# A change to a kernel

A Trainium2 kernel in raw Bass. Each change is traced through the code before it is run; then its result is given, and at the end why.

## The inputs

The reference program's inputs, by name, type and shape:

~~~text
x: float32 [64, 128, 128]
ctx_1024: float32 [64, 120, 128]
L0_xattn_Wq: float32 [128, 128]
L0_xattn_bq: float32 [128]
L0_xattn_Wk: float32 [128, 128]
L0_xattn_bk: float32 [128]
L0_xattn_Wv: float32 [128, 128]
L0_xattn_bv: float32 [128]
L0_ffn_router_w: float32 [8, 128]
L0_ffn_actor_w1: float32 [50, 128]
L0_ffn_actor_b1: float32 [50]
L0_ffn_actor_w2: float32 [6, 50]
L0_ffn_actor_b2: float32 [6]
L0_ffn_gate_w: float32 [8, 336, 128]
L0_ffn_up_w: float32 [8, 336, 128]
L0_ffn_down_w: float32 [8, 128, 336]
~~~

## The kernel

This version passes the check below. Parts that the changes do not touch are left out, as marked.

~~~python
from contextlib import ExitStack
import numpy as np
import concourse.bass as bass
from concourse import mybir
F32 = mybir.dt.float32
F16 = mybir.dt.float16
U32 = mybir.dt.uint32
ALU = mybir.AluOpType
ACT = mybir.ActivationFunctionType
AX = mybir.AxisListType
P = 128
BATCHES, CTX = 64, 120
BB = 4
NT = BB * P
NC = BB * CTX
BLOCKS = BATCHES // BB
EXPERTS, HIDDEN = 8, 336
ROWS = P // EXPERTS
TILES = HIDDEN // ROWS
ACTOR, KMAX = 50, 6
EPS = 1e-5
GELU_C, GELU_A = 0.7978845608028654, 0.044715
SCALE = float(P) ** -0.5
G_BANKS, U_BANKS = 2, 3
RING, HRING = 3, 6
DOWN_LAG = 4
PAIR = 2 * TILES
W_TOP = 256.0
H_SCALE = 2.0 ** -7
S_SCALE = 256.0
LO_PARTS_OF_TILE = {1: 7, 9: 8}
ROUTE_STEPS = 16
ROUTE0_SLOT = BLOCKS + 1
PART = TILES // 3
WEIGHT_PARTS = ((0, 0), (1, 0), (0, 1), (1, 1), (0, 2), (1, 2), (2, 0), (2, 1), (2, 2))
GATE_UP_PARTS = 6
HI_PARTS_OF_SLOT = {BLOCKS - 2: (0, 1), BLOCKS - 1: (1, 2), BLOCKS: (2, 4), BLOCKS + 1: (4, 6), BLOCKS + 2: (6, 9)}
LO_PARTS_OF_SLOT = {BLOCKS: (0, 2), BLOCKS + 1: (2, 4), BLOCKS + 2: (4, 7)}
def program(nc, x, ctx_t, consts, consts16, gate_t, up_t, down_t, out):
    x_blocks = x.rearrange("(t b p) d -> t p b d", b=BB, p=P)
    out_blocks = out.rearrange("(t b p) d -> t p b d", b=BB, p=P)
    ctx_blocks = ctx_t.rearrange("p (t n) -> t p n", n=NC)
    with ExitStack() as stack:
        def sb(name, shape, dt=F32):
            return stack.enter_context(nc.sbuf_tensor(name, shape, dt))
        def sem(name):
            return stack.enter_context(nc.semaphore(name))
        bank = [stack.enter_context(nc.psum_tensor(f"bank{k}", [P, 512], F32)) for k in range(8)]
        consts_sb = sb("consts_sb", [P, consts.shape[1]])
        start = 0
        def const(width, rows=P):
            nonlocal start
            start += width
            return consts_sb[0:rows, start - width:start]
# ... lines 55 to 78 left out
        x2_all = sb("x2_all", [P, BLOCKS, BB, P])
        xn_hi = sb("xn_hi", [P, BLOCKS, NT], F16)
        xn_lo = sb("xn_lo", [P, BLOCKS, NT], F16)
        route_exp = sb("route_exp", [P, BLOCKS, BB, EXPERTS])
        actor_log = sb("actor_log", [P, BLOCKS, BB, KMAX])
        x_in = [sb(f"x_in{k}", [P, BB, P]) for k in range(2)]
        ctx_in = [sb(f"ctx_in{k}", [P, NC]) for k in range(2)]
        stats1 = sb("stats1", [P, BB, 6])
        mv1 = [sb(f"mv1_{k}", [P, BB, 2]) for k in range(2)]
        ve1 = sb("ve1", [P, BB])
        rstd1 = sb("rstd1", [P, BB])
        xn_nat = [sb(f"xn_nat{k}", [P, BB, P]) for k in range(2)]
# ... lines 91 to 93 left out
        v_sb = [sb(f"v_sb{k}", [CTX, BB * P]) for k in range(2)]
        neg_max = [sb(f"neg_max{k}", [P, BB]) for k in range(2)]
        probs = sb("probs", [P, BB, CTX])
        sums = [sb(f"sums{k}", [P, BB]) for k in range(2)]
        inv_sum = sb("inv_sum", [P, BB])
        probs_t = sb("probs_t", [CTX, BB * P])
        stats2 = sb("stats2", [P, BB, 6])
        mv2 = [sb(f"mv2_{k}", [P, BB, 2]) for k in range(2)]
        ve2 = sb("ve2", [P, BB])
        rstd2 = [sb(f"rstd2_{k}", [P, BB]) for k in range(2)]
        xn2_nat = [sb(f"xn2_nat{k}", [P, BB, P]) for k in range(2)]
        xn2_t = sb("xn2_t", [P, NT])
        route_max = sb("route_max", [P, BB])
        a_sb = [sb(f"a_sb{k}", [ACTOR, NT]) for k in range(2)]
        shared = [sb(f"shared{k}", [P, NT]) for k in range(5)]
        a_sq, a_poly, a_arg, a_tanh, a_gelu2 = (buf[0:ACTOR, :] for buf in shared)
# ... lines 110 to 135 left out
        x_loaded = [sem(f"x_loaded{k}") for k in range(2)]
# ... lines 137 to 145 left out
        ln1_stats, ln1_mv, ln1_ve, ln1_rstd, xn_ready, xb_ready = (
            sem(n) for n in ("ln1_stats", "ln1_mv", "ln1_ve", "ln1_rstd", "xn_ready", "xb_ready"))
        t1_done, xnt_ready, kp_done, kt_ready, vp_done, v_ready, qp_done, qt_ready = (
            sem(n) for n in ("t1_done", "xnt_ready", "kp_done", "kt_ready", "vp_done", "v_ready", "qp_done",
                             "qt_ready"))
        e_done, max_ready, exp_done, pt_done, ptt_ready, o_done, inv_ready, x2_ready = (
            sem(n) for n in ("e_done", "max_ready", "exp_done", "pt_done", "ptt_ready", "o_done", "inv_ready",
                             "x2_ready"))
        ln2_stats, ln2_mv, ln2_ve, ln2_rstd, xn2_ready, t2_done, xn2t_ready, hi_ready, lo_ready = (
            sem(n) for n in ("ln2_stats", "ln2_mv", "ln2_ve", "ln2_rstd", "xn2_ready", "t2_done", "xn2t_ready",
                             "hi_ready", "lo_ready"))
        ah_done, a_ready, sq_ready, poly_ready, arg_ready, tanh_ready, gelu_ready, al_done, al_add, al_ready = (
            sem(n) for n in ("ah_done", "a_ready", "sq_ready", "poly_ready", "arg_ready", "tanh_ready",
                             "gelu_ready", "al_done", "al_add", "al_ready"))
        r_done, rmax_ready, rsub_ready, rexp_ready = (
            sem(n) for n in ("r_done", "rmax_ready", "rsub_ready", "rexp_ready"))
# ... lines 162 to 168 left out
        def wait(eng, s, value):
            if not isinstance(value, int) or value > 0:
                eng.wait_ge(s, value)
        def live(slot, lag):
            return not isinstance(slot, int) or 0 <= slot - lag < BLOCKS
        def weight_part(n):
            k, c = WEIGHT_PARTS[n]
            return k, slice(c * PART * P, (c + 1) * PART * P)
        def slots(eng, body):
            for s in range(-1, 4):
                body(s, s % 2)
            with eng.Fori(2, BLOCKS // 2 - 1) as i:
                body(2 * i, 0)
                body(2 * i + 1, 1)
            for s in range(BLOCKS - 2, BLOCKS + 4):
                body(s, s % 2)
        block = stack.enter_context(nc.Block())
        @block.sync
        def _(sp):
            def loads(b, par, n):
                wait(sp, xb_ready, b - 1)
                wait(sp, xn_ready, b - 1)
                sp.dma_start(x_in[par][:], x_blocks[b]).then_inc(x_loaded[par], 16)
                wait(sp, vp_done, b - 1)
                sp.dma_start(ctx_in[par][:], ctx_blocks[b]).then_inc(ctx_loaded[par], 16)
            loads(0, 0, 0)
# ... lines 195 to 207 left out
        def _(pe):
            mm = nc.tensor.matmul
            def upto(s, lag):
                return min(s - lag + 1, BLOCKS) if isinstance(s, int) else s - lag + 1
            def actor_logits(t, to_bank):
                pe.wait_ge(gelu_ready, t + 1)
                for b in range(BB):
                    last = mm(to_bank[:, b * KMAX:(b + 1) * KMAX], a_gelu2[:, b * P:(b + 1) * P], w2_sb,
                              start=True, stop=True)
                last.then_inc(al_done, 1)
            def slot(s, par):
                if live(s, 1):
                    pe.wait_ge(qt_ready, s)
                    wait(pe, exp_done, BB * (s - 1))
                    for b in range(BB):
                        last = mm(bank[4][:, b * CTX:(b + 1) * CTX], q_t[:, b * P:(b + 1) * P],
                                  k_t[:, b * CTX:(b + 1) * CTX], start=True, stop=True)
                    last.then_inc(e_done, 1)
                if live(s, 2):
                    pe.wait_ge(ptt_ready, s - 1)
                    pe.wait_ge(v_ready, s - 1)
                    wait(pe, x2_ready, s - 2)
                    for b in range(BB):
                        last = mm(bank[6][:, b * P:(b + 1) * P], probs_t[:, b * P:(b + 1) * P],
                                  v_sb[par][:, b * P:(b + 1) * P], start=True, stop=True)
                    last.then_inc(o_done, 1)
                if live(s, 0):
                    pe.wait_ge(xn_ready, s + 1)
                    wait(pe, xn2t_ready, s - 3)
                    for b in range(BB):
                        last = nc.tensor.transpose(bank[0][:, b * P:(b + 1) * P], xn_nat[par][:, b, :], ident_sb)
                    last.then_inc(t1_done, 1)
                    pe.wait_ge(ctx_loaded[par], 8 * (s - par) + 16)
                    wait(pe, kt_ready, s)
                    wait(pe, rsub_ready, s - 3)
                    mm(bank[1][:, 0:NC], wk_t, ctx_in[par][:], start=True, stop=True).then_inc(kp_done, 1)
                    wait(pe, v_ready, s)
                    for b in range(BB):
                        last = mm(bank[2][0:CTX, b * P:(b + 1) * P], ctx_in[par][:, b * CTX:(b + 1) * CTX], wv_t,
                                  start=True, stop=True)
                    last.then_inc(vp_done, 1)
                if live(s, 3):
                    pe.wait_ge(xn2_ready, s - 2)
                    wait(pe, xnt_ready, upto(s, 0))
                    for b in range(BB):
                        last = nc.tensor.transpose(bank[0][:, b * P:(b + 1) * P], xn2_nat[1 - par][:, b, :], ident_sb)
                    last.then_inc(t2_done, 1)
                if live(s, 0):
                    pe.wait_ge(xnt_ready, s + 1)
                    wait(pe, qt_ready, s)
                    wait(pe, al_add, s - 4)
                    mm(bank[3][:], wq_t, xn_t[:], start=True, stop=True).then_inc(qp_done, 1)
                if live(s, 1):
                    pe.wait_ge(exp_done, BB * s)
                    wait(pe, ptt_ready, s - 1)
                    for b in range(BB):
                        last = nc.tensor.transpose(bank[5][0:CTX, b * P:(b + 1) * P], probs[:, b, :], ident_sb)
                    last.then_inc(pt_done, 1)
                if live(s, 3):
                    pe.wait_ge(xn2t_ready, s - 2)
                    wait(pe, kt_ready, upto(s, 0))
                    for b in range(BB):
                        last = mm(bank[1][:, NC + b * EXPERTS:NC + (b + 1) * EXPERTS], xn2_t[:, b * P:(b + 1) * P],
                                  router_t, start=True, stop=True)
                    last.then_inc(r_done, 1)
                if live(s, 3):
                    wait(pe, a_ready, s - 3)
                    mm(bank[7][0:ACTOR, :], w1_t, xn2_t[:], start=True, stop=True).then_inc(ah_done, 1)
                if live(s, 4) and live(s, 3):
                    wait(pe, qt_ready, upto(s, 0))
                    actor_logits(s - 4, bank[3])
            pe.wait_ge(consts_in, 16)
            slots(pe, slot)
            def score_transposes(t):
                pe.wait_ge(route_step, ROUTE_STEPS * (t + 1))
                wait(pe, out_ready, t - 2)
                for b in range(BB):
                    last = nc.tensor.transpose(bank[7][0:2 * EXPERTS, :].bitcast(F16)[:, b * P:(b + 1) * P],
                                               score16[:, b, :], ident16_sb)
                last.then_inc(st_done, 1)
            def score_broadcast(t):
                pe.wait_ge(st_ready, t + 1)
                mm(bank[7][:], sel_sb, score_t[:], start=True, stop=True).then_inc(bc_done, 1)
            def result_transposes(t):
                pe.wait_ge(y_ready, t + 1)
                wait(pe, bc_ready, t + 3 if not isinstance(t, int) else min(t + 3, BLOCKS))
                for b in range(BB):
                    last = nc.tensor.transpose(bank[7][:, b * P:(b + 1) * P], y_sb[:, b * P:(b + 1) * P], ident_sb)
                last.then_inc(yt_done, 1)
            def split_product(dst, w, tile, hi, lo, start, stop):
                cols = slice(tile * P, (tile + 1) * P)
                mm(dst, w_hi[w][:, cols], lo, start=start, stop=False)
                mm(dst, w_lo[w][:, cols], hi, start=False, stop=False)
                return mm(dst, w_hi[w][:, cols], hi, start=False, stop=stop)
            def down(i, p):
                j, par = p % TILES, (p // TILES) % 2
                tile = PAIR * i + p
                pe.wait_ge(hid_lo_ready, tile + 1)
                if j == 0:
                    wait(pe, y_ready, 2 * i + par - 1)
                split_product(bank[5 + par][:], 2, j, hid_hi[p % HRING][:], hid_lo[p % HRING][:],
                              j == 0, j == TILES - 1).then_inc(down_done, 1)
            def pair(i, first):
                for p in range(PAIR):
                    par, j = divmod(p, TILES)
                    t = 2 * i + par
                    tile = PAIR * i + p
                    part, of_part = divmod(p, PART)
                    new_part = first and par == 0 and of_part == 0
                    if new_part:
                        pe.wait_ge(w_lo_done, 2 * part + 1)
                    wait(pe, silu_ready, tile - G_BANKS + 1)
                    split_product(bank[p % G_BANKS][:], 0, j, xn_hi[:, t, :], xn_lo[:, t, :], True, True)\
                        .then_inc(gate_done, 1)
                    if new_part:
                        pe.wait_ge(w_lo_done, 2 * part + 2)
                    wait(pe, hid_ready, tile - U_BANKS + 1)
                    split_product(bank[2 + p % U_BANKS][:], 1, j, xn_hi[:, t, :], xn_lo[:, t, :], True, True)\
                        .then_inc(up_done, 1)
                    if p >= DOWN_LAG or not first:
                        if first and p - DOWN_LAG < TILES and (p - DOWN_LAG) % PART == 0:
                            pe.wait_ge(w_lo_done, GATE_UP_PARTS + (p - DOWN_LAG) // PART + 1)
                        down(i, p - DOWN_LAG)
                    if first and p == 2:
                        pe.wait_ge(bc_ready, 1)
                        actor_logits(BLOCKS - 1, bank[7])
                    if j == 12 and not (par == 1 and isinstance(i, int) and i == BLOCKS // 2 - 1):
                        score_transposes(t + 1)
                    if j == 14 and not (par == 1 and isinstance(i, int) and i == BLOCKS // 2 - 1):
                        score_broadcast(t + 1)
                    if j == 18 and not (first and par == 0):
                        result_transposes(t - 1)
            pe.wait_ge(lo_ready, BLOCKS)
            pe.wait_ge(hi_ready, BLOCKS)
            pe.wait_ge(al_ready, BLOCKS - 1)
            pe.wait_ge(rsub_ready, BLOCKS)
            pe.wait_ge(x2_ready, BLOCKS)
            pe.wait_ge(a_ready, BLOCKS)
            pe.wait_ge(consts16_in, 16)
            score_transposes(0)
            score_broadcast(0)
            pair(0, True)
            with pe.Fori(1, BLOCKS // 2 - 1) as i:
                pair(i, False)
            pair(BLOCKS // 2 - 1, False)
            for p in range(PAIR - DOWN_LAG, PAIR):
                down(BLOCKS // 2 - 1, p)
            result_transposes(BLOCKS - 1)
        @block.scalar
        def _(act):
            af = nc.scalar.activation
            def weight_high(n):
                k, cols = weight_part(n)
                act.wait_ge(w_chain, 4)
                af(w_hi[k][:, cols], raw[k][:, cols], ACT.Copy, scale=w_mul[:, k:k + 1]).then_inc(w_hi_done, 1)
            def slot(s, par):
                if live(s, 0):
                    act.wait_ge(t1_done, s + 1)
                    wait(act, qp_done, s)
                    af(xn_t[:], bank[0][:], ACT.Copy).then_inc(xnt_ready, 1)
                if live(s, 1):
                    pe_prev = 1 - par
                    act.wait_ge(max_ready, s)
                    wait(act, pt_done, s - 1)
                    wait(act, inv_ready, s - 2)
                    for b in range(BB):
                        af(probs[:, b, :], bank[4][:, b * CTX:(b + 1) * CTX], ACT.Exp, bias=neg_max[pe_prev][:, b:b + 1],
                           accum_out=sums[pe_prev][:, b:b + 1]).then_inc(exp_done, 1)
                if live(s, 0):
                    act.wait_ge(kp_done, s + 1)
                    wait(act, e_done, s)
                    af(k_t[:], bank[1][:, 0:NC], ACT.Identity, bias=bk_col).then_inc(kt_ready, 1)
                if live(s, 3):
                    act.wait_ge(t2_done, s - 2)
                    wait(act, ah_done, s - 3)
                    wait(act, hi_ready, s - 3)
                    wait(act, lo_ready, s - 3)
                    af(xn2_t[:], bank[0][:], ACT.Copy).then_inc(xn2t_ready, 1)
                if live(s, 4):
                    act.wait_ge(arg_ready, s - 3)
                    wait(act, gelu_ready, s - 4)
                    af(a_tanh, a_arg, ACT.Tanh, scale=GELU_C).then_inc(tanh_ready, 1)
                if live(s, 0):
                    act.wait_ge(qp_done, s + 1)
                    af(q_t[:], bank[3][:], ACT.Identity, bias=bq_scaled[:], scale=SCALE).then_inc(qt_ready, 1)
                if live(s, 4):
                    act.wait_ge(rsub_ready, s - 3)
                    af(route_exp[:, s - 4, :, :], route_exp[:, s - 4, :, :], ACT.Exp).then_inc(rexp_ready, 1)
                if live(s, 1):
                    act.wait_ge(pt_done, s)
                    wait(act, o_done, s - 1)
                    af(probs_t[:], bank[5][0:CTX, :], ACT.Copy).then_inc(ptt_ready, 1)
                if live(s, 3):
                    act.wait_ge(ah_done, s - 2)
                    wait(act, gelu_ready, s - 4)
                    af(a_sb[1 - par][:], bank[7][0:ACTOR, :], ACT.Identity, bias=b1_col)\
                        .then_inc(a_ready, 1)
                    act.wait_ge(a_ready, s - 2)
                    wait(act, poly_ready, s - 3)
                    af(a_sq, a_sb[1 - par][:], ACT.Square, scale=GELU_A ** 0.5).then_inc(sq_ready, 1)
                if isinstance(s, int):
                    for n in range(*HI_PARTS_OF_SLOT.get(s, (0, 0))):
                        weight_high(n)
                    if s == BLOCKS + 2:
                        score_copy(0)
            def score_copy(t):
                act.wait_ge(st_done, t + 1)
                wait(act, bc_done, t)
                af(score_t[:], bank[7][0:2 * EXPERTS, :].bitcast(F16)[:, 0:NT], ACT.Copy).then_inc(st_ready, 1)
            def score_spread(t, par):
                act.wait_ge(bc_done, t + 1)
                wait(act, weighted_ready, TILES * (t - 1))
                af(score_bc[par], bank[7][:], ACT.Copy, scale=1.0 / S_SCALE).then_inc(bc_ready, 1)
            def result_copy(t, par):
                act.wait_ge(down_done, TILES * (t + 1))
                wait(act, yt_done, t)
                af(y_sb, bank[5 + par][:], ACT.Copy, scale=y_scale[:, 1:2]).then_inc(y_ready, 1)
            def high_part(i, p):
                tile = PAIR * i + p
                act.wait_ge(hid_ready, tile + 1)
                wait(act, down_done, tile - HRING + 1)
                af(hid_hi[p % HRING][:], hid[p % RING], ACT.Copy).then_inc(hid_hi_ready, 1)
            def pair(i, first):
                for p in range(PAIR):
                    par, j = divmod(p, TILES)
                    t = 2 * i + par
                    tile = PAIR * i + p
                    act.wait_ge(gate_done, tile + 1)
                    wait(act, weighted_ready, tile - RING + 1)
                    af(silu[p % RING], bank[p % G_BANKS][:], ACT.Silu, scale=silu_scale[:]).then_inc(silu_ready, 1)
                    if p >= 2 or not first:
                        high_part(i, p - 2)
                    if j == 12 and not (par == 1 and isinstance(i, int) and i == BLOCKS // 2 - 1):
                        score_copy(t + 1)
                    if j == 14 and not (par == 1 and isinstance(i, int) and i == BLOCKS // 2 - 1):
                        score_spread(t + 1, 1 - par)
                    if j == DOWN_LAG + 1 and not (first and par == 0):
                        result_copy(t - 1, 1 - par)
# ... lines 446 to 452 left out
            act.wait_ge(w_chain, 6)
            act.wait_ge(w_lo_done, GATE_UP_PARTS)
            nc.scalar.preload_act_table(ACT.Silu)
            score_spread(0, 0)
# ... lines 457 to 464 left out
        def _(pool):
# ... lines 466 to 470 left out
            def slot(s, par):
                nxt = 1 - par
                if live(s, 4):
                    pool.wait_ge(sq_ready, s - 3)
                    wait(pool, arg_ready, s - 4)
                    g.tensor_tensor(a_poly, a_sq, a_sb[par][:], ALU.mult).then_inc(poly_ready, 1)
                    pool.wait_ge(poly_ready, s - 3)
                    wait(pool, tanh_ready, s - 4)
                    g.tensor_tensor(a_arg, a_poly, a_sb[par][:], ALU.add).then_inc(arg_ready, 1)
                if live(s, 0):
                    g.tensor_tensor(x2_all[:, s, :, :], x_in[par][:],
                                    bv_sb.unsqueeze(1).broadcast_to([P, BB, P]), ALU.add).then_inc(xb_ready, 1)
                if live(s, -1):
                    pool.wait_ge(ln1_mv, s + 2)
                    wait(pool, ln1_rstd, s + 1)
                    g.tensor_tensor(ve1[:], mv1[nxt][:, :, 1], eps_sb[:], ALU.add).then_inc(ln1_ve, 1)
                    pool.wait_ge(ln1_ve, s + 2)
                    wait(pool, xn_ready, s + 1)
                    g.tensor_tensor(rstd1[:], ve1[:], neg_half[:], ALU.pow).then_inc(ln1_rstd, 1)
                if live(s, 2):
                    pool.wait_ge(ln2_mv, s - 1)
                    wait(pool, ln2_rstd, s - 2)
                    g.tensor_tensor(ve2[:], mv2[par][:, :, 1], eps_sb[:], ALU.add).then_inc(ln2_ve, 1)
                    pool.wait_ge(ln2_ve, s - 1)
                    wait(pool, xn2_ready, s - 3)
                    g.tensor_tensor(rstd2[par][:], ve2[:], neg_half[:], ALU.pow).then_inc(ln2_rstd, 1)
                if live(s, 3):
                    pool.wait_ge(hi_ready, s - 2)
                    g.tensor_tensor(xn_lo[:, s - 3, :], xn2_t[:], xn_hi[:, s - 3, :], ALU.subtract).then_inc(lo_ready, 1)
                if isinstance(s, int) and s == 3:
                    pool.wait_ge(w_stat, 3)
                    g.partition_all_reduce(w_top[:], w_abs[:], P, bass.bass_isa.ReduceOp.max).then_inc(w_all, 1)
            slots(pool, slot)
            with pool.Fori(0, BLOCKS // 2) as i:
# ... lines 505 to 514 left out
        def _(dve):
            v = nc.vector
            def weight_magnitude(k):
                dve.wait_ge(weights_in[k], 16)
                v.tensor_reduce(w_abs[:, k:k + 1], raw[k], AX.X, ALU.max, apply_absolute_value=True)\
                    .then_inc(w_stat, 1)
            def weight_scales():
                dve.wait_ge(w_all, 1)
                v.tensor_scalar(w_pow[:], w_top[:], 1e-30, None, ALU.max).then_inc(w_chain, 1)
                dve.wait_ge(w_chain, 1)
                v.tensor_scalar(w_pow[:].bitcast(U32), w_pow[:].bitcast(U32), 0x7F800000, None, ALU.bitwise_and)\
                    .then_inc(w_chain, 1)
                dve.wait_ge(w_chain, 2)
                v.reciprocal(w_inv[:], w_pow[:]).then_inc(w_chain, 1)
                dve.wait_ge(w_chain, 3)
                v.tensor_scalar(w_mul[:], w_inv[:], W_TOP / 2, None, ALU.mult).then_inc(w_chain, 1)
                v.tensor_scalar(silu_scale[:], w_pow[:, 0:1], 2 / W_TOP, None, ALU.mult)
                v.tensor_scalar(h_scale[:], w_inv[:, 0:1], H_SCALE / 2, None, ALU.mult)
                v.tensor_tensor(y_scale[:, 0:1], w_pow[:, 0:1], w_pow[:, 1:2], ALU.mult).then_inc(w_chain, 1)
                dve.wait_ge(w_chain, 5)
                v.tensor_scalar(y_scale[:, 1:2], y_scale[:, 0:1], w_pow[:, 2:3], 8.0 / (W_TOP * W_TOP * H_SCALE),
                                ALU.mult, ALU.mult).then_inc(w_chain, 1)
            def weight_low(n):
                k, cols = weight_part(n)
                dve.wait_ge(w_hi_done, n + 1)
                v.scalar_tensor_tensor(w_lo[k][:, cols], raw[k][:, cols], w_mul[:, k:k + 1], w_hi[k][:, cols],
                                       ALU.mult, ALU.subtract).then_inc(w_lo_done, 1)
            def actor_logits(t, of_bank):
                dve.wait_ge(al_done, t + 1)
                wait(dve, al_ready, t)
                v.scalar_tensor_tensor(al_raw[:], of_bank[:, 0:BB * KMAX].rearrange("p (b k) -> p b k", b=BB), 0.5,
                                       b2_sb.unsqueeze(1).broadcast_to([P, BB, KMAX]), ALU.mult, ALU.add)\
                    .then_inc(al_add, 1)
                dve.wait_ge(al_add, t + 1)
                v.tensor_scalar(actor_log[:, t, :, :], al_raw[:], -30.0, 30.0, ALU.max, ALU.min).then_inc(al_ready, 1)
            def slot(s, par):
                nxt = 1 - par
                if live(s, 1):
                    dve.wait_ge(e_done, s)
                    wait(dve, exp_done, BB * (s - 2))
                    v.tensor_reduce(neg_max[nxt][:], bank[4][:, 0:NC].rearrange("p (b n) -> p b n", b=BB), AX.X,
                                    ALU.max, negate=True).then_inc(max_ready, 1)
                if live(s, 3):
                    dve.wait_ge(ln2_rstd, s - 2)
                    wait(dve, t2_done, s - 4)
                    for b in range(BB):
                        last = v.tensor_scalar(xn2_nat[nxt][:, b, :], x2_all[:, s - 3, b, :], mv2[nxt][:, b, 0:1],
                                               rstd2[nxt][:, b:b + 1], ALU.subtract, ALU.mult)
                    last.then_inc(xn2_ready, 1)
                if live(s, 2):
                    wait(dve, x2_ready, s - 2)
                    v.reciprocal(inv_sum[:], sums[par][:]).then_inc(inv_ready, 1)
                    dve.wait_ge(o_done, s - 1)
                    dve.wait_ge(xb_ready, s - 1)
                    dve.wait_ge(inv_ready, s - 1)
                    for b in range(BB):
                        last = v.scalar_tensor_tensor(x2_all[:, s - 2, b, :], bank[6][:, b * P:(b + 1) * P],
                                                      inv_sum[:, b:b + 1], x2_all[:, s - 2, b, :], ALU.mult, ALU.add)
                    last.then_inc(x2_ready, 1)
                if live(s, -1):
                    wait(dve, ln1_mv, s + 1)
                    dve.wait_ge(x_loaded[nxt], 8 * (s + 1 - nxt) + 16)
                    for b in range(BB):
                        last = v.bn_stats(stats1[:, b, :], x_in[nxt][:, b, :])
                    last.then_inc(ln1_stats, 1)
                    dve.wait_ge(ln1_stats, s + 2)
                    wait(dve, xn_ready, s)
                if live(s, 2):
                    dve.wait_ge(x2_ready, s - 1)
                    wait(dve, ln2_mv, s - 2)
                if live(s, 0):
                    dve.wait_ge(vp_done, s + 1)
                    wait(dve, o_done, s - 1)
                    v.tensor_copy(v_sb[par][:], bank[2][0:CTX, :]).then_inc(v_ready, 1)
                if live(s, -1):
                    for b in range(BB):
                        last = v.bn_aggr(mv1[nxt][:, b, :], stats1[:, b, :])
                    last.then_inc(ln1_mv, 1)
                if live(s, 4):
                    dve.wait_ge(tanh_ready, s - 3)
                    wait(dve, al_done, s - 4)
                    v.scalar_tensor_tensor(a_gelu2, a_tanh, 1.0, a_sb[par][:], ALU.add, ALU.mult)\
                        .then_inc(gelu_ready, 1)
                if live(s, 2):
                    for b in range(BB):
                        last = v.bn_stats(stats2[:, b, :], x2_all[:, s - 2, b, :])
                    last.then_inc(ln2_stats, 1)
                if live(s, 2):
                    dve.wait_ge(ln2_stats, s - 1)
                    wait(dve, xn2_ready, s - 3)
                logits = bank[1][:, NC:NC + BB * EXPERTS].rearrange("p (b e) -> p b e", b=BB)
                if live(s, 3):
                    dve.wait_ge(r_done, s - 2)
                    wait(dve, rsub_ready, s - 3)
                    v.tensor_reduce(route_max[:], logits, AX.X, ALU.max).then_inc(rmax_ready, 1)
                if live(s, 2):
                    for b in range(BB):
                        last = v.bn_aggr(mv2[par][:, b, :], stats2[:, b, :])
                    last.then_inc(ln2_mv, 1)
                if live(s, 3):
                    dve.wait_ge(rmax_ready, s - 2)
                    v.tensor_tensor(route_exp[:, s - 3, :, :], logits,
                                    route_max[:].unsqueeze(2).broadcast_to([P, BB, EXPERTS]), ALU.subtract)\
                        .then_inc(rsub_ready, 1)
                if live(s, -1):
                    dve.wait_ge(ln1_rstd, s + 2)
                    wait(dve, t1_done, s)
                    for b in range(BB):
                        last = v.tensor_scalar(xn_nat[nxt][:, b, :], x_in[nxt][:, b, :], mv1[nxt][:, b, 0:1],
                                               rstd1[:, b:b + 1], ALU.subtract, ALU.mult)
                    last.then_inc(xn_ready, 1)
                if live(s, 3):
                    dve.wait_ge(xn2t_ready, s - 2)
                    v.tensor_copy(xn_hi[:, s - 3, :], xn2_t[:]).then_inc(hi_ready, 1)
                if live(s, 4) and live(s, 3):
                    actor_logits(s - 4, bank[3])
                if isinstance(s, int) and 0 <= s < 3:
                    weight_magnitude(s)
                if isinstance(s, int) and s == BLOCKS - 2:
                    weight_scales()
                if isinstance(s, int):
                    for n in range(*LO_PARTS_OF_SLOT.get(s, (0, 0))):
                        weight_low(n)
                if isinstance(s, int) and s == ROUTE0_SLOT:
                    dve.wait_ge(rexp_ready, 1)
                    route_probs(0)
                    route_count(0)
                    route_rank(0)
                    route_scores(0)
            def step(ins, t, n):
                ins.then_inc(route_step, 1)
                dve.wait_ge(route_step, ROUTE_STEPS * t + n)
            def over(col, n):
                return col.unsqueeze(2).broadcast_to([P, BB, n])
            def route_probs(t):
                step(v.tensor_reduce(p_sum[:], route_exp[:, t, :, :], AX.X, ALU.add), t, 1)
                step(v.reciprocal(p_inv[:], p_sum[:]), t, 2)
                step(v.tensor_tensor(prob[:], route_exp[:, t, :, :], over(p_inv[:], EXPERTS), ALU.mult), t, 3)
            def route_count(t):
                step(v.tensor_reduce(al_max[:], actor_log[:, t, :, :], AX.X, ALU.max), t, 4)
                step(v.tensor_tensor(al_less[:], actor_log[:, t, :, :], over(al_max[:], KMAX), ALU.is_lt), t, 5)
                step(v.scalar_tensor_tensor(al_cand[:], al_less[:], float(EXPERTS),
                                            iota_sb.unsqueeze(1).broadcast_to([P, BB, KMAX]), ALU.mult, ALU.add), t, 6)
                step(v.tensor_reduce(k_less1[:], al_cand[:], AX.X, ALU.min), t, 7)
            def route_rank(t):
                shape = [P, BB, EXPERTS, EXPERTS]
                mine = prob[:].unsqueeze(3).broadcast_to(shape)
                other = prob[:].unsqueeze(2).broadcast_to(shape)
                step(v.tensor_tensor(beats[:], other, mine, ALU.is_gt), t, 8)
                step(v.tensor_tensor(ties[:], other, mine, ALU.is_equal), t, 9)
                step(v.tensor_tensor(ties_lo[:], ties[:], tri_sb.unsqueeze(1).broadcast_to(shape), ALU.mult), t, 10)
                step(v.tensor_tensor(ahead[:], beats[:], ties_lo[:], ALU.add), t, 11)
                step(v.tensor_reduce(rank[:], ahead[:], AX.X, ALU.add), t, 12)
            def route_scores(t):
                step(v.tensor_tensor(chosen[:], rank[:], over(k_less1[:], EXPERTS), ALU.is_le), t, 13)
                step(v.tensor_tensor(score[:], prob[:], chosen[:], ALU.mult), t, 14)
                wait(dve, st_done, t)
                step(v.tensor_scalar(score16[:, :, 0:EXPERTS], score[:], S_SCALE, None, ALU.mult), t, 15)
                step(v.scalar_tensor_tensor(score16[:, :, EXPERTS:], score[:], S_SCALE, score16[:, :, 0:EXPERTS],
                                            ALU.mult, ALU.subtract), t, 16)
            def result(t, par):
                dve.wait_ge(yt_done, t + 1)
                if not isinstance(t, int) or t >= 2:
                    dve.wait_ge(stored[par], 8 * (t - par))
                v.tensor_tensor(out_sb[par], bank[7][:].rearrange("p (b d) -> p b d", b=BB), x2_all[:, t, :, :],
                                ALU.add).then_inc(out_ready, 1)
            def low_part(i, p):
                tile = PAIR * i + p
                dve.wait_ge(hid_hi_ready, tile + 1)
                v.tensor_tensor(hid_lo[p % HRING][:], hid[p % RING], hid_hi[p % HRING][:], ALU.subtract)\
                    .then_inc(hid_lo_ready, 1)
            def pair(i, first):
                last_pair = isinstance(i, int) and i == BLOCKS // 2 - 1
                for p in range(PAIR):
                    par, j = divmod(p, TILES)
                    t = 2 * i + par
                    tile = PAIR * i + p
                    if p >= 2 or not first:
                        low_part(i, p - 2)
                    dve.wait_ge(weighted_ready, tile + 1)
                    dve.wait_ge(up_done, tile + 1)
                    wait(dve, hid_lo_ready, tile - RING + 1)
                    v.scalar_tensor_tensor(hid[p % RING], bank[2 + p % U_BANKS][:], h_scale[:], weighted[p % RING],
                                           ALU.mult, ALU.mult).then_inc(hid_ready, 1)
                    if first and p == 3:
                        actor_logits(BLOCKS - 1, bank[7])
                    if first and p in LO_PARTS_OF_TILE:
                        weight_low(LO_PARTS_OF_TILE[p])
                    if not (par == 1 and last_pair):
                        if j == 2:
                            route_probs(t + 1)
                        if j == 4:
                            route_count(t + 1)
                        if j == 6:
                            route_rank(t + 1)
                        if j == 8:
                            route_scores(t + 1)
                    if j == 19 and not (first and par == 0):
                        result(t - 1, 1 - par)
            slots(dve, slot)
            pair(0, True)
            with dve.Fori(1, BLOCKS // 2 - 1) as i:
                pair(i, False)
            pair(BLOCKS // 2 - 1, False)
            for p in range(PAIR - 2, PAIR):
                low_part(BLOCKS // 2 - 1, p)
            result(BLOCKS - 1, 1)
def kernel(x, ctx_1024, L0_xattn_Wq, L0_xattn_bq, L0_xattn_Wk, L0_xattn_bk, L0_xattn_Wv, L0_xattn_bv,
           L0_ffn_router_w, L0_ffn_actor_w1, L0_ffn_actor_b1, L0_ffn_actor_w2, L0_ffn_actor_b2,
           L0_ffn_gate_w, L0_ffn_up_w, L0_ffn_down_w):
    import concourse.bacc as bacc
    from concourse.bass_utils import run_bass_kernel_spmd
    def units(w):
        w = np.asarray(w).reshape(EXPERTS, TILES, ROWS, P)
        return w.transpose(3, 1, 0, 2).reshape(P, TILES * P)
    down = np.asarray(L0_ffn_down_w).reshape(EXPERTS, P, TILES, ROWS).transpose(0, 3, 2, 1).reshape(P, TILES * P)
    col = np.arange(P)
    def rows(a, n=P):
        a = np.asarray(a)
        if a.ndim == 1:
            return np.broadcast_to(a, (n, a.size))
        return np.concatenate([a, np.zeros((n - a.shape[0], a.shape[1]), a.dtype)])
# ... lines 737 to 754 left out
    args = [nc.dram_tensor(f"in_{n}", a.shape, mybir.dt.from_np(a.dtype), kind="ExternalInput").ap()
            for n, a in arrays.items()]
    args.append(nc.dram_tensor("out", (BATCHES * P, P), F32, kind="ExternalOutput").ap())
# ... lines 758 to 761 left out
~~~

## The check

Each version is built for the chip and then run in the instruction-level simulator with its race detector on. The run must end, and the outputs must be finite and agree with the reference within bounds. A version can fail by a data race, a semaphore race, a deadlock, NaN or inf, wrong values, a read of memory that it has not written, or a refusal by the build. The simulator fills memory that was never written with NaN and refuses most reads of bytes that still belong to an earlier tile.

## Change 1, to the kernel above

~~~diff
--- before.py
+++ after.py
@@ -29,6 +29,12 @@
 H_SCALE = 2.0 ** -7
 S_SCALE = 256.0
 LO_PARTS_OF_TILE = {1: 7, 9: 8}
+ROUTE_STEPS = 16
+PART = TILES // 3
+WEIGHT_PARTS = ((0, 0), (1, 0), (0, 1), (1, 1), (0, 2), (1, 2), (2, 0), (2, 1), (2, 2))
+GATE_UP_PARTS = 6
+HI_PARTS_OF_SLOT = {BLOCKS - 2: (0, 1), BLOCKS - 1: (1, 2), BLOCKS: (2, 8), BLOCKS + 2: (8, 9)}
+LO_PARTS_OF_TILE = {4: 7, 9: 8}
 ROUTE_STEPS = 16
 ROUTE0_SLOT = BLOCKS + 1
 PART = TILES // 3
@@ -266,6 +272,8 @@
                 if live(s, 3):
                     pe.wait_ge(xn2t_ready, s - 2)
                     wait(pe, kt_ready, upto(s, 0))
+                    if not live(s, 0):
+                        pe.wait_ge(rsub_ready, s - 3)
                     for b in range(BB):
                         last = mm(bank[1][:, NC + b * EXPERTS:NC + (b + 1) * EXPERTS], xn2_t[:, b * P:(b + 1) * P],
                                   router_t, start=True, stop=True)
@@ -328,7 +336,11 @@
                         if first and p - DOWN_LAG < TILES and (p - DOWN_LAG) % PART == 0:
                             pe.wait_ge(w_lo_done, GATE_UP_PARTS + (p - DOWN_LAG) // PART + 1)
                         down(i, p - DOWN_LAG)
-                    if first and p == 2:
+                    if first and p == 0:
+                        score_transposes(0)
+                    if first and p == 1:
+                        score_broadcast(0)
+                    if first and p == 3:
                         pe.wait_ge(bc_ready, 1)
                         actor_logits(BLOCKS - 1, bank[7])
                     if j == 12 and not (par == 1 and isinstance(i, int) and i == BLOCKS // 2 - 1):
@@ -344,8 +356,6 @@
             pe.wait_ge(x2_ready, BLOCKS)
             pe.wait_ge(a_ready, BLOCKS)
             pe.wait_ge(consts16_in, 16)
-            score_transposes(0)
-            score_broadcast(0)
             pair(0, True)
             with pe.Fori(1, BLOCKS // 2 - 1) as i:
                 pair(i, False)
@@ -539,6 +549,68 @@
                 dve.wait_ge(w_hi_done, n + 1)
                 v.scalar_tensor_tensor(w_lo[k][:, cols], raw[k][:, cols], w_mul[:, k:k + 1], w_hi[k][:, cols],
                                        ALU.mult, ALU.subtract).then_inc(w_lo_done, 1)
+            def row_max(t, p):
+                dve.wait_ge(e_done, t + 1)
+                wait(dve, exp_done, BB * (t - 1))
+                v.tensor_reduce(neg_max[p][:], bank[4][:, 0:NC].rearrange("p (b n) -> p b n", b=BB), AX.X,
+                                ALU.max, negate=True).then_inc(max_ready, 1)
+            def norm2(t, p):
+                dve.wait_ge(ln2_rstd, t + 1)
+                wait(dve, t2_done, t - 1)
+                for b in range(BB):
+                    last = v.tensor_scalar(xn2_nat[p][:, b, :], x2_all[:, t, b, :], mv2[p][:, b, 0:1],
+                                           rstd2[p][:, b:b + 1], ALU.subtract, ALU.mult)
+                last.then_inc(xn2_ready, 1)
+            def residual(t, p):
+                wait(dve, x2_ready, t)
+                v.reciprocal(inv_sum[:], sums[p][:]).then_inc(inv_ready, 1)
+                dve.wait_ge(o_done, t + 1)
+                dve.wait_ge(xb_ready, t + 1)
+                dve.wait_ge(inv_ready, t + 1)
+                for b in range(BB):
+                    last = v.scalar_tensor_tensor(x2_all[:, t, b, :], bank[6][:, b * P:(b + 1) * P],
+                                                  inv_sum[:, b:b + 1], x2_all[:, t, b, :], ALU.mult, ALU.add)
+                last.then_inc(x2_ready, 1)
+            def stats_1(t, p):
+                wait(dve, ln1_mv, t)
+                dve.wait_ge(x_loaded[p], 8 * (t - p) + 16)
+                for b in range(BB):
+                    last = v.bn_stats(stats1[:, b, :], x_in[p][:, b, :])
+                last.then_inc(ln1_stats, 1)
+                dve.wait_ge(ln1_stats, t + 1)
+                wait(dve, xn_ready, t - 1)
+            def aggregate_1(t, p):
+                for b in range(BB):
+                    last = v.bn_aggr(mv1[p][:, b, :], stats1[:, b, :])
+                last.then_inc(ln1_mv, 1)
+            def norm1(t, p):
+                dve.wait_ge(ln1_rstd, t + 1)
+                wait(dve, t1_done, t - 1)
+                for b in range(BB):
+                    last = v.tensor_scalar(xn_nat[p][:, b, :], x_in[p][:, b, :], mv1[p][:, b, 0:1],
+                                           rstd1[:, b:b + 1], ALU.subtract, ALU.mult)
+                last.then_inc(xn_ready, 1)
+            def stats_2_waits(t):
+                dve.wait_ge(x2_ready, t + 1)
+                wait(dve, ln2_mv, t)
+            def stats_2(t):
+                for b in range(BB):
+                    last = v.bn_stats(stats2[:, b, :], x2_all[:, t, b, :])
+                last.then_inc(ln2_stats, 1)
+                dve.wait_ge(ln2_stats, t + 1)
+                wait(dve, xn2_ready, t - 1)
+            def aggregate_2(t, p):
+                for b in range(BB):
+                    last = v.bn_aggr(mv2[p][:, b, :], stats2[:, b, :])
+                last.then_inc(ln2_mv, 1)
+            def values(t, p):
+                dve.wait_ge(vp_done, t + 1)
+                wait(dve, o_done, t - 1)
+                v.tensor_copy(v_sb[p][:], bank[2][0:CTX, :]).then_inc(v_ready, 1)
+            def gelu(t, p):
+                dve.wait_ge(tanh_ready, t + 1)
+                wait(dve, al_done, t)
+                v.scalar_tensor_tensor(a_gelu2, a_tanh, 1.0, a_sb[p][:], ALU.add, ALU.mult).then_inc(gelu_ready, 1)
             def actor_logits(t, of_bank):
                 dve.wait_ge(al_done, t + 1)
                 wait(dve, al_ready, t)
@@ -547,100 +619,99 @@
                     .then_inc(al_add, 1)
                 dve.wait_ge(al_add, t + 1)
                 v.tensor_scalar(actor_log[:, t, :, :], al_raw[:], -30.0, 30.0, ALU.max, ALU.min).then_inc(al_ready, 1)
+            router_logits = bank[1][:, NC:NC + BB * EXPERTS].rearrange("p (b e) -> p b e", b=BB)
+            def router_max(t):
+                dve.wait_ge(r_done, t + 1)
+                wait(dve, rsub_ready, t)
+                v.tensor_reduce(route_max[:], router_logits, AX.X, ALU.max).then_inc(rmax_ready, 1)
+            def router_less_max(t):
+                dve.wait_ge(rmax_ready, t + 1)
+                v.tensor_tensor(route_exp[:, t, :, :], router_logits,
+                                route_max[:].unsqueeze(2).broadcast_to([P, BB, EXPERTS]), ALU.subtract)\
+                    .then_inc(rsub_ready, 1)
+            def high(t):
+                dve.wait_ge(xn2t_ready, t + 1)
+                v.tensor_copy(xn_hi[:, t, :], xn2_t[:]).then_inc(hi_ready, 1)
             def slot(s, par):
                 nxt = 1 - par
+                if isinstance(s, int) and s >= BLOCKS:
+                    return
                 if live(s, 1):
-                    dve.wait_ge(e_done, s)
-                    wait(dve, exp_done, BB * (s - 2))
-                    v.tensor_reduce(neg_max[nxt][:], bank[4][:, 0:NC].rearrange("p (b n) -> p b n", b=BB), AX.X,
-                                    ALU.max, negate=True).then_inc(max_ready, 1)
-                if live(s, 3):
-                    dve.wait_ge(ln2_rstd, s - 2)
-                    wait(dve, t2_done, s - 4)
-                    for b in range(BB):
-                        last = v.tensor_scalar(xn2_nat[nxt][:, b, :], x2_all[:, s - 3, b, :], mv2[nxt][:, b, 0:1],
-                                               rstd2[nxt][:, b:b + 1], ALU.subtract, ALU.mult)
-                    last.then_inc(xn2_ready, 1)
+                    row_max(s - 1, nxt)
+                if live(s, 3):
+                    norm2(s - 3, nxt)
                 if live(s, 2):
-                    wait(dve, x2_ready, s - 2)
-                    v.reciprocal(inv_sum[:], sums[par][:]).then_inc(inv_ready, 1)
-                    dve.wait_ge(o_done, s - 1)
-                    dve.wait_ge(xb_ready, s - 1)
-                    dve.wait_ge(inv_ready, s - 1)
-                    for b in range(BB):
-                        last = v.scalar_tensor_tensor(x2_all[:, s - 2, b, :], bank[6][:, b * P:(b + 1) * P],
-                                                      inv_sum[:, b:b + 1], x2_all[:, s - 2, b, :], ALU.mult, ALU.add)
-                    last.then_inc(x2_ready, 1)
+                    residual(s - 2, par)
                 if live(s, -1):
-                    wait(dve, ln1_mv, s + 1)
-                    dve.wait_ge(x_loaded[nxt], 8 * (s + 1 - nxt) + 16)
-                    for b in range(BB):
-                        last = v.bn_stats(stats1[:, b, :], x_in[nxt][:, b, :])
-                    last.then_inc(ln1_stats, 1)
-                    dve.wait_ge(ln1_stats, s + 2)
-                    wait(dve, xn_ready, s)
+                    stats_1(s + 1, nxt)
                 if live(s, 2):
-                    dve.wait_ge(x2_ready, s - 1)
-                    wait(dve, ln2_mv, s - 2)
+                    stats_2_waits(s - 2)
                 if live(s, 0):
-                    dve.wait_ge(vp_done, s + 1)
-                    wait(dve, o_done, s - 1)
-                    v.tensor_copy(v_sb[par][:], bank[2][0:CTX, :]).then_inc(v_ready, 1)
+                    values(s, par)
                 if live(s, -1):
-                    for b in range(BB):
-                        last = v.bn_aggr(mv1[nxt][:, b, :], stats1[:, b, :])
-                    last.then_inc(ln1_mv, 1)
+                    aggregate_1(s + 1, nxt)
                 if live(s, 4):
-                    dve.wait_ge(tanh_ready, s - 3)
-                    wait(dve, al_done, s - 4)
-                    v.scalar_tensor_tensor(a_gelu2, a_tanh, 1.0, a_sb[par][:], ALU.add, ALU.mult)\
-                        .then_inc(gelu_ready, 1)
+                    gelu(s - 4, par)
                 if live(s, 2):
-                    for b in range(BB):
-                        last = v.bn_stats(stats2[:, b, :], x2_all[:, s - 2, b, :])
-                    last.then_inc(ln2_stats, 1)
+                    stats_2(s - 2)
+                if live(s, 3):
+                    router_max(s - 3)
                 if live(s, 2):
-                    dve.wait_ge(ln2_stats, s - 1)
-                    wait(dve, xn2_ready, s - 3)
-                logits = bank[1][:, NC:NC + BB * EXPERTS].rearrange("p (b e) -> p b e", b=BB)
-                if live(s, 3):
-                    dve.wait_ge(r_done, s - 2)
-                    wait(dve, rsub_ready, s - 3)
-                    v.tensor_reduce(route_max[:], logits, AX.X, ALU.max).then_inc(rmax_ready, 1)
-                if live(s, 2):
-                    for b in range(BB):
-                        last = v.bn_aggr(mv2[par][:, b, :], stats2[:, b, :])
-                    last.then_inc(ln2_mv, 1)
-                if live(s, 3):
-                    dve.wait_ge(rmax_ready, s - 2)
-                    v.tensor_tensor(route_exp[:, s - 3, :, :], logits,
-                                    route_max[:].unsqueeze(2).broadcast_to([P, BB, EXPERTS]), ALU.subtract)\
-                        .then_inc(rsub_ready, 1)
+                    aggregate_2(s - 2, par)
+                if live(s, 3):
+                    router_less_max(s - 3)
                 if live(s, -1):
-                    dve.wait_ge(ln1_rstd, s + 2)
-                    wait(dve, t1_done, s)
-                    for b in range(BB):
-                        last = v.tensor_scalar(xn_nat[nxt][:, b, :], x_in[nxt][:, b, :], mv1[nxt][:, b, 0:1],
-                                               rstd1[:, b:b + 1], ALU.subtract, ALU.mult)
-                    last.then_inc(xn_ready, 1)
-                if live(s, 3):
-                    dve.wait_ge(xn2t_ready, s - 2)
-                    v.tensor_copy(xn_hi[:, s - 3, :], xn2_t[:]).then_inc(hi_ready, 1)
-                if live(s, 4) and live(s, 3):
+                    norm1(s + 1, nxt)
+                if live(s, 3):
+                    high(s - 3)
+                if live(s, 4):
                     actor_logits(s - 4, bank[3])
                 if isinstance(s, int) and 0 <= s < 3:
                     weight_magnitude(s)
                 if isinstance(s, int) and s == BLOCKS - 2:
                     weight_scales()
-                if isinstance(s, int):
-                    for n in range(*LO_PARTS_OF_SLOT.get(s, (0, 0))):
-                        weight_low(n)
-                if isinstance(s, int) and s == ROUTE0_SLOT:
-                    dve.wait_ge(rexp_ready, 1)
-                    route_probs(0)
-                    route_count(0)
-                    route_rank(0)
-                    route_scores(0)
+            def drain():
+                z = BLOCKS - 1
+                row_max(z, 1)
+                norm2(z - 2, 1)
+                residual(z - 1, 0)
+                dve.wait_ge(rexp_ready, 1)
+                route_probs(0)
+                route_count(0)
+                gelu(z - 3, 0)
+                stats_2_waits(z - 1)
+                stats_2(z - 1)
+                router_max(z - 2)
+                aggregate_2(z - 1, 0)
+                router_less_max(z - 2)
+                high(z - 2)
+                actor_logits(z - 3, bank[3])
+                route_rank(0)
+                residual(z, 1)
+                stats_2_waits(z)
+                stats_2(z)
+                aggregate_2(z, 1)
+                norm2(z - 1, 0)
+                gelu(z - 2, 1)
+                high(z - 1)
+                norm2(z, 1)
+                router_max(z - 1)
+                router_less_max(z - 1)
+                weight_low(0)
+                weight_low(1)
+                high(z)
+                route_scores(0)
+                actor_logits(z - 2, bank[3])
+                weight_low(2)
+                router_max(z)
+                router_less_max(z)
+                weight_low(3)
+                gelu(z - 1, 0)
+                weight_low(4)
+                weight_low(5)
+                actor_logits(z - 1, bank[3])
+                weight_low(6)
+                gelu(z, 1)
             def step(ins, t, n):
                 ins.then_inc(route_step, 1)
                 dve.wait_ge(route_step, ROUTE_STEPS * t + n)
@@ -696,7 +767,7 @@
                     wait(dve, hid_lo_ready, tile - RING + 1)
                     v.scalar_tensor_tensor(hid[p % RING], bank[2 + p % U_BANKS][:], h_scale[:], weighted[p % RING],
                                            ALU.mult, ALU.mult).then_inc(hid_ready, 1)
-                    if first and p == 3:
+                    if first and p == 4:
                         actor_logits(BLOCKS - 1, bank[7])
                     if first and p in LO_PARTS_OF_TILE:
                         weight_low(LO_PARTS_OF_TILE[p])
@@ -712,6 +783,7 @@
                     if j == 19 and not (first and par == 0):
                         result(t - 1, 1 - par)
             slots(dve, slot)
+            drain()
             pair(0, True)
             with dve.Fori(1, BLOCKS // 2 - 1) as i:
                 pair(i, False)
~~~

### Trace

1. Diff inventory.
 - Constants: a block is inserted before the old `ROUTE_STEPS` lines. It holds a second `HI_PARTS_OF_SLOT` and `LO_PARTS_OF_TILE = {4: 7, 9: 8}`.
 - PE slot: `rsub_ready, s - 3` is waited on before router products (bank 1) when `live(s, 0)` is false.
 - PE pair: `score_transposes(0)` goes to p=0, `score_broadcast(0)` to p=1, and the last actor logits move from p=2 to p=3 (bank 7).
 - DVE: slot pieces become functions. Slots from 16 up return, and `drain()` replaces them, with weight parts 0..6 and route 0 inside.
 - DVE pair: `actor_logits(15)` moves from p=3 to p=4, part 7 from tile 1 to tile 4.

2. Constants. BLOCKS=16, TILES=21, PART=7. The old `HI_PARTS_OF_SLOT` still follows the insert, so it wins: ACT makes parts 0 (slot 14), 1 (15), 2-3 (16), 4-5 (17), 6-8 (18). The new tile dict survives, because its old definition precedes it. `LO_PARTS_OF_SLOT` and `ROUTE0_SLOT` are no longer read. The drain must therefore be tested against the later high parts.

3. DVE slots -1..15. Comparing functions with removed code: `row_max(s-1,nxt)` waits e_done s and exp_done 4(s-2), as before. `residual(s-2,par)` keeps x2_ready s-2, o_done s-1, xb_ready s-1, inv_ready s-1. `stats_1(s+1,nxt)` waits `x_loaded` at 8(s+1-nxt)+16. At s=-1, nxt=0 gives block 0 and value 16. A middle slot s=8 gives `norm2(5,1)`, ln2_rstd 6, t2_done 4, identical. For s<16, `live(s,4)` implies `live(s,3)`. Last trip s=15: values(15), gelu(11), router 12, high(12), actor(11).

4. Drain, first part, z=15. Is any wait unreachable?
 - `row_max(15,1)` needs e_done 16: PE slot 16 needs qt_ready 16 and exp_done 60, both from ACT slot 15.
 - `norm2(13,1)` needs ln2_rstd 14, Pool slot 15. `residual(14,0)` needs o_done 15, with ptt_ready 15 and x2_ready 14 present.
 - `rexp_ready` 1 and actor_log block 0 are old. `gelu(12,0)` needs tanh_ready 13: ACT slot 16 passes t2_done 14 (norm2(13) issued), hi/lo 13 and arg_ready 13.
 - `router_max(13)` needs r_done 14; the new PE wait is rsub_ready 13, already met in slot 15. `actor_logits(12)` needs al_done 13, after gelu_ready 13.

5. Drain, middle. `residual(15,1)` needs o_done 16, hence ptt_ready 16 from ACT slot 16. `aggregate_2(15,1)` follows. `norm2(14,0)` needs ln2_rstd 15 from Pool slot 16, after ln2_mv 15. `gelu(13,1)` needs tanh_ready 14 in ACT slot 17, preceded by t2_done 15 (norm2(14)), hi_ready 14, and lo_ready 14 (Pool slot 16). `high(14)` follows. `norm2(15,1)` needs Pool slot 17, which passes sq_ready 14 and ln2_mv 16. `router_max(14)` needs r_done 15; PE wants rsub_ready 14, given by `router_less_max(13)`.

6. Drain, end, with the overridden high parts. `weight_low(0)`, `(1)` need w_hi_done 2, from ACT slot 15. `high(15)` needs xn2t_ready 16: ACT slot 18, after t2_done 16, hi 15, lo 15. `weight_low(2)`, `(3)` need 4 (slot 16). `router_max(15)` needs r_done 16 with rsub_ready 15 given. `gelu(14,0)` needs tanh_ready 15, in ACT slot 18. Parts 4 and 5 need 6 (slot 17). `actor_logits(14)` needs al_done 15 after gelu_ready 15. `weight_low(6)` needs w_hi_done 7: ACT slot 18 needs ah_done 16, gelu_ready 14 and poly_ready 15, all reachable.

7. Does the last `gelu(15,1)` close a cycle? It needs tanh_ready 16 in ACT slot 19, behind `score_copy(0)`, which waits st_done 1. PE now raises that inside pair 0. PE needs al_ready 15, rsub 16, hi/lo 16, a_ready 16, w_lo_done 2 and route_step 16. Every DVE source precedes `gelu(15)` in the drain, so no cycle forms.

8. Pair start. PE p=1 broadcast needs st_ready 1, from ACT slot 18. p=2's gate needs silu_ready 1: ACT passes slot 19, w_chain 6, w_lo_done 6, then bc_done 1 (given at p=1). p=3 needs silu_ready 2 and hid_ready 1; DVE enters pair after gelu(15), then PE waits gelu_ready 16 and bc_ready 1. DVE p=4 needs up_done 5; PE p=4 needs hid_ready 2, available. al_done 16 came at p=3. No hang.

9. Reordered reads in DVE. `reciprocal` of `sums[1]` for block 15: does anything order it after exp_done 64? `router_max(13)` waited r_done 14, and PE waited exp_done 64 before those products. `mv2[1]` for 15: stats_2(15) waits xn2_ready 14, which norm2(13) gave. `inv_sum`, `route_max`, `stats2` and `al_raw` retain x2_ready, rsub_ready, ln2_mv and al_ready waits. Route steps wait 1..16 in order. The Trainium skill's VectorE page warns that DRAIN does not protect same-engine read after write; these explicit waits do.

10. PSUM. Bank 3 for logits t in slots 16-18 has no al_add wait on PE; gelu_ready t+1 must imply al_add t. The DVE order is actor(11), gelu(12), actor(12), gelu(13), actor(13), gelu(14), and actor waits al_add itself, so it holds. Bank 1: logits 14 overwriting 13 would collide with `router_less_max(13)`; the new rsub wait closes it. Banks 0-4 in the pair follow hi 16, rsub 16, al_ready 15. The PSUM page of the Trainium skill makes any two-engine same-bank access an error, so bank 7 matters: transposes follow a_ready 16, the broadcast follows st_ready 1, logits follow bc_ready 1. `score_transposes(1)` at p=12 waits route_step 32, which DVE reaches after its p=4 read.

11. Weight parts and logs in the pair. Part 6 is wanted at p=4 (w_lo_done 7, drain); part 7 at p=11 (8, DVE tile 4); part 8 at p=18 (9, tile 9). At tile 4 `actor_logits(15)` precedes `route_count(1)`. al_ready increments stay in order.

12. Hidden aliases: the definitions of raw, silu, hid, weighted and score_bc are left out. ACT's w_lo_done 6 and PE's al_ready 15 now come later in DVE order than before, leaving only weight_low(6) and gelu(15) after. The a_gelu2 read moves past gate 3, but the three-deep ring buffers are all first written for tiles 0..2 in either version, and hid_hi[2] follows gate_done 5. Nothing printed opens a conflict.

13. Weighing. No cycle, unordered access or changed value was found. The riskiest access is PE's bank 1 router products against the delayed DVE read, closed by `pe.wait_ge(rsub_ready, s - 3)`; bank 3 is closed by the gelu/actor order. The overridden table only delays ACT's high parts. The forecast is a pass, with residual doubt over the hidden buffer layout.

Verdict before the run: it passes the check (chance of passing: 88 in 100).

### Result

The version passed the check.

## Why change 1 passed

A near version failed with a data race:

~~~text
PsumBankConflict: PSUM bank conflict (core 0): PE WRITE(bank1) and the earlier DVE READ(bank1) both use PSUM bank 1, partitions 0-31, and nothing orders them: the earlier instruction is DVE instruction #604 and engine PE is only synchronized with DVE instructions through #602.
Prior Instruction I-4696 : DVE TensorTensor wait:S[rmax_ready]>=15 out=[dt.float32@route_exp_set+448:[[512, 128], [1, 32]]] in=[dt.float32@bank1_set+480:[[512, 128], [1, 32]], dt.float32@route_max_set:[[4, 128], [1, 4], [0, 8]]] op=AluOpType.subtract  update:S[rsub_ready]++1
[cut]
~~~

From that version to this one:

~~~diff
--- before.py
+++ after.py
@@ -273,4 +273,6 @@
                     pe.wait_ge(xn2t_ready, s - 2)
                     wait(pe, kt_ready, upto(s, 0))
+                    if not live(s, 0):
+                        pe.wait_ge(rsub_ready, s - 3)
                     for b in range(BB):
                         last = mm(bank[1][:, NC + b * EXPERTS:NC + (b + 1) * EXPERTS], xn2_t[:, b * P:(b + 1) * P],
~~~

The easiest place to break is bank 1 in the drain. `drain()` issues `norm2(z - 1, 0)`, `high(z - 1)`, `norm2(z, 1)`, then `router_max(z - 1)` and `router_less_max(z - 1)`. So xn2_ready 16 and hi_ready 15, which lead through the ACT copy to xn2t_ready 16, do not show that block 14's logits have been read. At s=18 `live(s, 0)` is false, so the earlier rsub wait before the K product is skipped too.

The added `pe.wait_ge(rsub_ready, s - 3)` waits for 15, the increment of `router_less_max(14)`, before PE writes block 15's logits.

The near version lacks exactly this wait. Its message names the DVE subtract with `rmax_ready>=15`, output offset 448 = 14·32 and input offset 480 = NC. PE knows DVE only through #602, likely the last instruction of `norm2(15, 1)`; the read is #604. The PE write is not printed, but is likely block 15's first router product.

In the old kernel `router_less_max(14)` preceded `high(14)` and `norm2(15)`, so xn2t_ready 16 covered it.

The PSUM page states the rule: two engines must not access the same bank and quadrant at once. The message reports the missing order. No chip run is shown.

The trace in hindsight. The forecast was right. Step 10 decided it by naming the added rsub wait as what keeps bank 1 right, but with the wrong pair. "logits 14 overwriting 13 would collide" is false: `router_less_max(13)` precedes `high(z - 2)` and `norm2(z - 1, 0)`, so xn2t_ready 15 already orders it. The exposed pair is 15 over 14.

Step 10, "any two-engine same-bank access an error", is false: the page says at once, in the same bank and quadrant.

Step 12, "ACT's w_lo_done 6 ... come later in DVE order", is false: `weight_low(5)` now precedes `actor_logits(z - 1, bank[3])`, where it used to follow it.

Step 12 rested on left-out buffer layouts; the pass settles that doubt for the simulator only.

To carry over. When a software pipeline's tail is reordered by hand, check for each PSUM bank whether the semaphore the next writer waits on is still issued after the last read. Waits guarded by `live(s, 0)` vanish exactly in those tail slots.
